# A change to a kernel

A Trainium2 kernel in raw Bass. Each change is traced through the code before it is run; then its result is given, and at the end why.

## The inputs

From the reference program:

~~~python
kernel_name = 'mk_xattn_ffn_d4_seqx_r8_f1ecb8'
~~~

The reference program's inputs, by name, type and shape:

~~~text
x: float32 [16, 64, 512]
ctx_4096: float32 [16, 64, 512]
L0_xattn_Wq: float32 [64, 64]
L0_xattn_bq: float32 [64]
L0_xattn_Wk: float32 [64, 64]
L0_xattn_bk: float32 [64]
L0_xattn_Wv: float32 [64, 64]
L0_xattn_bv: float32 [64]
L0_xattn_Wo: float32 [64, 64]
L0_xattn_bo: float32 [64]
L0_ffn_w_gate: float32 [256, 512]
L0_ffn_s_wgate: float32 [256]
L0_ffn_w_up: float32 [256, 512]
L0_ffn_s_wup: float32 [256]
L0_ffn_w_down: float32 [512, 256]
L0_ffn_s_wdown: float32 [512]
L0_ffn_inv_gate: float32 [512]
L0_ffn_inv_up: float32 [512]
L0_ffn_inv_inter: float32 [256]
L1_xattn_Wq: float32 [512, 4096]
L1_xattn_Wk: float32 [512, 1024]
L1_xattn_Wv: float32 [512, 1024]
L1_xattn_Wo: float32 [4096, 512]
L1_xattn_q_norm_w: float32 [128]
L1_xattn_k_norm_w: float32 [128]
L1_ffn_weight: float32 [512, 512]
L1_ffn_bias: float32 [512]
L2_xattn_Wq: float32 [512, 512]
L2_xattn_Wk: float32 [512, 128]
L2_xattn_Wv: float32 [512, 128]
L2_xattn_Wo: float32 [512, 512]
L2_ffn_A: float32 [64, 16, 512]
L2_ffn_B: float32 [64, 512, 16]
L2_ffn_Wr: float32 [64, 512]
L3_xattn_Wq: float32 [1536, 512]
L3_xattn_Wk: float32 [384, 512]
L3_xattn_Wv: float32 [384, 512]
L3_xattn_Wo: float32 [512, 1536]
L3_ffn_weight_q3: int32 [8192, 32]
L3_ffn_weight_ranges: float16 [8192, 2]
L3_ffn_bias: float16 [512]
~~~

## The kernel

This version passes the check below. Parts that the changes do not touch are left out, as marked.

~~~python
from contextlib import ExitStack
import numpy as np
import concourse.bass as bass
from concourse import mybir
F32 = mybir.dt.float32
F32R = mybir.dt.float32r
BF16 = mybir.dt.bfloat16
F16 = mybir.dt.float16
I32 = mybir.dt.int32
ALU = mybir.AluOpType
ACT = mybir.ActivationFunctionType
AX = mybir.AxisListType.X
ADD, SUB, MUL, MAX, MIN = ALU.add, ALU.subtract, ALU.mult, ALU.max, ALU.min
NT = 8
# ... lines 15 to 19 left out
def view(ap, offset, dims):
    return bass.AP(tensor=ap.tensor, offset=ap.offset + offset, ap=[list(ap.ap[0])] + [list(d) for d in dims])
# ... lines 22 to 25 left out
def pipeline(starts, stages, first=()):
    at = {s: i for i, s in enumerate(starts)}
    ks = sorted(reversed(range(len(stages))), key=lambda k: stages[k][0] not in first)
# ... lines 29 to 40 left out
def stage_order():
    order = []
    def run(steps, *pipes):
        n = 0
        while steps is None or n < steps:
            for k, p in enumerate(pipes):
                got = next(p, None)
# ... lines 48 to 50 left out
                else:
                    order.extend(got)
            n += 1
    def together(stages, *sides):
        for k in range(len(stages) + 1):
            for side, at in sides:
                if at == k:
                    run(1, side)
            if k < len(stages) and stages[k] is not None:
                order.append(stages[k])
    def unit_steps(n, stages):
        for step in range(n + max(late for _, late in stages)):
            yield [(name, step - late) if 0 <= step - late < n else None for name, late in stages]
    def batch_steps(n, stages):
        for step in range(n + max(late for _, late, _ in stages)):
            yield [(name, on(step - late)) for name, late, on in stages
                   if 0 <= step - late < n and on(step - late) is not None]
    def odd(u):
# ... lines 69 to 76 stand in the diff
    l1 = [("l1_q", 0), ("l1_b", 1), ("l1_t", 2), ("l1_k", 0), ("l1_s", 1), ("l1_n", 0), ("l1_z", 1), ("l1_v", 2),
          ("l1_d", 3)]
    f1 = ["f1_stats", "f1_norm", "f1_quant", "f1_wait", "f1_turn", "f1_mm", "l2_stats", "l2_rows", "l2_turn"]
    ffn1 = pipeline([3 * t for t in range(NT)], [(s, None if s == "f1_wait" else every) for s in f1])
    l2_kv = pipeline(range(4), [("l2_kv", every)])
# ... lines 82 to 90 left out
    f3 = ["f3_stats", "f3_rows", "f3_turn", "f3_wait", "f3_mm"]
    ffn3 = pipeline([2 * t + 1 for t in range(NT)], [(s, None if s == "f3_wait" else every) for s in f3])
    order.append(("begin", 0))
    att0, att1 = unit_steps(4 * NT, l0), unit_steps(8 * NT, l1)
    for step in range(4 * NT + 4):
# ... lines 96 to 105 stand in the diff
            order.append(("l0_bias", 0))
# ... lines 107 to 113 stand in the diff
    order.append(("l1_load", 0))
    for _ in range(4):
        together(next(att1), (ffn0, 3), (ffn0, 6), (ffn0, 9))
    order.append(("f1_begin", 0))
    for step, stages in enumerate(att1, 7):
        sides = {64: [(l2_kv, 0)], 65: [(l2_kv, 0), (l2_kv, 3)], 66: [(l2_kv, 0)]}.get(step, [])
        if step < 59:
            together(stages)
        elif step == 59:
            together(stages, (ffn1, 9))
        else:
            together(stages, *sides, (ffn1, 4), (ffn1, 8), (ffn1, 9))
    order.append(("l2_begin", 0))
    for step in range(16 + 6):
        for name, i in next(pipe2):
            if name == "ffn1":
                for k in range(3):
                    if step == 0 and k != 1:
                        order.extend([("l2_q", k), ("l2_q", k + 1)])
                    if step == 1 and k == 0:
                        order.append(("l2_q", 4))
                    run(1, ffn1)
            elif name == "l2_q":
                order.extend((name, j) for j in i)
            else:
                order.append((name, i))
        if 3 <= step < 7:
            order.extend(("f2_split", j) for j in range(2 * step - 6, 2 * step - 4))
        if step == 7:
            order.append(("f2_begin", 0))
        if step == 13:
            order.append(("l3_load", 0))
    order.append(("l3_begin", 0))
    for step, stages in enumerate(pipe2):
        turns = [s for s in stages if s[0] == "l3_turn"]
        order.extend([s for s in stages if s not in turns] + kv.get(step, []) + turns)
        if step == 1:
            order.append(("l3_first", 0))
    order.extend(("l3_q", j) for j in range(4))
    order.append(("l3_main", 0))
    order.extend([("l3_q", 4), ("l3_q", 5), ("l3_keys", 3)])
    for step, stages in enumerate(att3):
# ... lines 156 to 159 left out
        if step < 27:
            together(stages)
        else:
            together(stages, (ffn3, 2), (ffn3, len(stages)))
    run(None, ffn3)
    order.append(("end", 0))
    for t in range(NT):
        k = order.index(("f0_turn", t)) + 1
        k += [s for s, _ in order[k:]].index("l0_weigh" if t < NT - 2 else "l1_k") + 1
        order.insert(k, ("f0_turn_u", t))
# ... lines 170 to 259 left out
        self.bank, self.n = bank, n
# ... lines 261 to 269 left out
PSUM = psum_table()
def layer_norms():
    stats, rows = {}, {}
    for stage, i in ORDER:
        if stage == "l0_norm" and i % 4 == 0:
            stats["l0", i // 4] = len(stats)
        elif stage.endswith("_stats"):
            stats[stage[:2], i] = len(stats)
        if stage == "l0_rows" and i % 4 == 0:
            rows["l0", i // 4] = len(rows)
        elif stage in ("f0_norm", "f1_norm") or stage.endswith("_rows") and stage != "l0_rows":
# ... lines 281 to 289 left out
class Gate:
    def __init__(self, e, own):
        self.e, self.own, self.n, self.met = e, own, 0, {}
    def wait_ge(self, sem, value):
        if value > self.met.get(sem.name, 0):
            self.e.wait_ge(sem, value)
            self.met[sem.name] = value
    def mark(self, ins):
        self.n += 1
        ins.then_inc(self.own, 1)
class PoolGate(Gate):
    def __init__(self, e, own):
        super().__init__(e, own)
# ... lines 303 to 309 left out
def build_program(nc, d, out):
    ctx = ExitStack()
    with ctx:
        def sb(name, shape, dt=F32):
            return ctx.enter_context(nc.sbuf_tensor(name, shape, dt))
        def sem(name):
            return ctx.enter_context(nc.semaphore(name))
        S = Signals()
        full = [sem(f"bank{b}_full") for b in range(8)]
        free = [sem(f"bank{b}_free") for b in range(8)]
        for use in PSUM.values():
            use.full, use.free = full[use.bank], free[use.bank]
# ... lines 322 to 328 stand in the diff
                                        sem("f0_q_inter"))
        S.f0h, S.f0l = sem("f0_high"), sem("f0_low")
        S.x0f, S.cth, S.ctl = sem("f0_x"), sem("ctx_high"), sem("ctx_low")
        S.xh, S.ss, S.v, S.rr = sem("x_high"), sem("l1_squares"), sem("l1_v"), sem("l1_rms")
        S.wkh, S.wkl, S.w2h, S.w2l = sem("w1_high"), sem("w1_low"), sem("w2kv_high"), sem("w2kv_low")
        S.w3h, S.w3l, S.w3kh, S.w3kl = sem("w3_high"), sem("w3_low"), sem("w3kv_high"), sem("w3kv_low")
        S.f3h, S.f3l = sem("f3_high"), sem("f3_low")
        S.wo3h, S.wo3l, S.oh3 = sem("wo3_high"), sem("wo3_low"), sem("l3_out_high")
        S.wqh, S.wql, S.woh, S.wol = sem("wq_high"), sem("wq_low"), sem("wo_high"), sem("wo_low")
        S.m, S.r, S.pn, S.oh = sem("att_max"), sem("att_reciprocal"), sem("att_probs"), sem("att_out_high")
        S.f2h, S.f2l = sem("f2_high"), sem("f2_low")
        S.mx4, S.xb = sem("mxfp4"), sem("x_bias")
        S.kx, S.m2, S.r2, S.p2 = sem("l2_k_masked"), sem("l2_max"), sem("l2_reciprocal"), sem("l2_probs")
        S.e2 = sem("l2_exp")
        S.vx = sem("l2_v_zero")
        S.nm, S.g2, S.w3f = sem("f2_max"), sem("f2_exp"), sem("f3_weight")
# ... lines 345 to 348 left out
        D.w0, D.pad, D.band, D.wo = sem("d_w0"), sem("d_pad"), sem("d_band"), sem("d_wo0")
# ... lines 350 to 357 left out
        def bank(use):
            return banks[use.bank // 2][:, 512 * (use.bank % 2):512 * (use.bank % 2) + 512]
# ... lines 360 to 372 left out
        CXf = [sb(n, [128, 8192])[:, :] for n in ("CXhf", "CXlf")]
        cT, LT = CXf[1], CXf[0]
# ... lines 375 to 413 left out
            def al(n, dt=F32):
                k = n if dt in (F32, I32) else (n + 1) // 2
                a = big[:, pos[0]:pos[0] + k]
                pos[0] += k
                assert pos[0] <= hi <= BIG, (pos[0], hi)
                return a if dt == F32 else a.bitcast(dt)
            return al
        def slots(al, n, size, dt=F32):
            return [al(size, dt) for _ in range(n)]
# ... lines 423 to 426 left out
        def x_tiles(part, c, t, n):
            return view(part, c * 2048 + t * 256 + 64, [[256, n], [1, 128]])
        def x_tile(part, t):
            return view(part, t * 256 + 64, [[2048, 4], [1, 128]])
        def f0_high(k, c, n=1):
            return view((CXh, CXl)[k], c * 2048 + (NT - 2) * 256 + 64, ([[2048, n]] if n > 1 else []) + [[256, 2], [1, 128]])
        def f0_parts(j):
            if j < 4:
                k, c = divmod(j, 2)
                x, y = [w[:, 512 * c:512 * c + 512].rearrange("p (c t n) -> p c t n", c=2, t=2) for w in (wgu[k], (wgl, wul)[k])]
                return x, f0_high(k, 2 * c, 2), y
            c = slice(0, 512) if j == 4 else slice(512, 768)
# ... lines 439 to 445 left out
        def f2_parts(j):
            c = slice(512 * j, 512 * j + 512)
# ... lines 448 to 450 left out
        def ctx_rows(part, c, half):
            return view(part, c * 2048 + half * 1024, [[256, 4], [192, 2], [1, 64]])
        def three(xh, xl, yh, yl):
            return (xh, yh), (xh, yl), (xl, yh)
        def q2_rows(b, rp):
            lo = (b % 2 * 2 + rp) * 2048 + b // 2 * 256 + 64
            return CXf[1][:, lo:lo + 128]
# ... lines 458 to 476 stand in the diff
        s0 = slots(al, 6, 12)
        g0, u0, e0, it0 = al(256), al(256), al(256), al(256, BF16)
        mg, mgp = al(1), al(1)
        xi0 = e0
        al = carve(R0 + 22792, RW)
# ... lines 482 to 484 left out
        al = carve(RW, BIG)
        wq1, w1 = al(2048), al(1024)
        wo1 = [big[:, R1 + 2048:R1 + 4096]] + [big[:, RF:RF + 2048]] * 7
        al = carve(R0, R1)
        sq, ss, rr = slots(al, 2, 128), slots(al, 2, 8), slots(al, 2, 8)
        m1, z1, r1 = slots(al, 2, 4), slots(al, 2, 4), slots(al, 2, 4)
        qn, kn, v1 = slots(al, 2, 512), slots(al, 2, 256), slots(al, 4, 256)
        QT, KT, E1, PT1 = slots(al, 2, 512), slots(al, 2, 256), slots(al, 2, 512), slots(al, 2, 512)
        al = carve(RF + 2048, R0 + 27288)
# ... lines 494 to 496 left out
        am4, s4 = slots(al, 2, 16), slots(al, 2, 16)
        e4, r4, q4, xT4 = al(512), al(512), slots(al, 2, 512, BF16), slots(al, 2, 512, BF16)
        al = carve(RW, BIG)
        w2q, w2kv = al(2048).rearrange("p (c r n) -> p c r n", c=4, r=4), al(1024)
        al = carve(RF, RF + 8)
        km = al(4)
        al = carve(R0, R0 + 9784)
        KX, VXa, sm = slots(al, 2, 256), al(640), slots(al, 6, 512)
        VX = [VXa[:, 128 * k:128 * k + 128] for k in range(5)]
        PT2, O2 = slots(al, 2, 1024), slots(al, 2, 512)
        m2, z2, r2 = slots(al, 4, 8), slots(al, 2, 8), slots(al, 2, 8)
        al = carve(R0 + 12384, R0 + 17504)
        w2o = al(2048).rearrange("p (r n) -> p r n", r=4)
        K2, V2 = al(1024), al(2048)
        al = carve(R0 + 9784, R0 + 12384)
        s5, s51, s52 = slots(al, 2, 64), slots(al, 2, 64), slots(al, 2, 64)
        m51, m52, nm, g5 = slots(al, 2, 8), slots(al, 2, 8), slots(al, 2, 2), slots(al, 2, 64)
        hg, hT = al(1024), al(1024)
        wr = quarters(big[:, R0 + 19040:R0 + 19296])
        al = carve(RF + 8, RW)
        wa = al(4096)
        wb = al(4096).rearrange("p (j n) -> p j n", j=8)
        al = carve(R0, R0 + 8192)
# ... lines 520 to 524 left out
        al = carve(R0 + 28256, RW)
        m3, z3, r3 = slots(al, 2, 4), slots(al, 2, 4), slots(al, 2, 4)
        al = carve(RW, BIG)
        E3, PT3 = slots(al, 2, 512), [al(512), big[:, R0 + 11832:R0 + 12344]]
# ... lines 529 to 531 left out
        mn, mx = [x.bitcast(F16) for x in CXf]
# ... lines 533 to 554 left out
        def xn_user(kind, t):
            if kind == "l0":
                return PSUM["l0_qk", 4 * t, "q"]
# ... lines 558 to 570 left out
        def tensor_program(pe):
# ... lines 572 to 595 left out
            def l0_bias(_):
                p = PSUM["l0_bias", 0, "bo"]
                on.wait_ge(D.wo, 16)
                pe.matmul(bank(p)[:, 0:1], wob, bv0, start=True, stop=True).then_inc(p.full, 1)
            def l0_qk(u):
                t, g = divmod(u, 4)
# ... lines 602 to 604 left out
                p = PSUM["l0_qk", u, "q"]
                on.wait_ge(D.w0, 16)
                rows_made(on, "l0", t)
                on.wait_ge(p.free, p.n)
                pe.matmul(bank(p), wq0, xn[:, XN["l0", t] % 2, :], start=True, stop=True).then_inc(p.full, 1)
                p = PSUM["l0_qk", u, "k"]
# ... lines 611 to 647 stand in the diff
                on.wait_ge(D.ident, 16)
                on.wait_ge(p.free, p.n)
                for i in range(4):
                    a = pe.transpose(bank(p)[:, i * 128:i * 128 + 128], em[u % 3][:, i * 128:i * 128 + 128], ident[:, :])
                a.then_inc(p.full, 1)
            def l0_weigh(u):
                pT, pv = PSUM["l0_turn", u, "T"], PSUM["l0_project", u, "v"]
                on.wait_ge(pT.free, pT.n + 1)
                on.wait_ge(pv.free, pv.n + 1)
# ... lines 657 to 668 stand in the diff
            def l0_out(u):
                for k in range(2):
                    pa = PSUM["l0_weigh", u, k]
                    on.wait_ge(pa.free, pa.n + 1)
# ... lines 673 to 681 stand in the diff
                turn_ints(PSUM["f0_turn", t, "g"], xg0, 4)
            def f0_turn_u(t):
                on.wait_ge(S.qu, t + 1)
                turn_ints(PSUM["f0_turn_u", t, "u"], xu0, 4)
            def f0_gate(t):
# ... lines 687 to 689 left out
                for k, (turned, q, lo) in enumerate(((PSUM["f0_turn", t, "g"], qgT, wgl), (PSUM["f0_turn_u", t, "u"], quT, wul))):
                    on.wait_ge(turned.free, turned.n + 1)
                    for c in range(4):
                        x = q[:, c * 128:c * 128 + 128]
                        pe.matmul(bank(p)[:, 256 * k:256 * k + 256], x, f0_high(k, c), start=(c == 0), stop=False,
                                  skip_group_check=True)
                        a = pe.matmul(bank(p)[:, 256 * k:256 * k + 256], x, lo[:, c * 256:c * 256 + 256],
                                      start=False, stop=(c == 3), skip_group_check=True)
# ... lines 698 to 701 left out
            def f0_down(t):
# ... lines 703 to 707 left out
                pe.matmul(bank(p), x0, wdh[:, 0:512], start=True, stop=False, skip_group_check=True)
                pe.matmul(bank(p), x0, wdl[:, 0:512], start=False, stop=False, skip_group_check=True)
                pe.matmul(bank(p)[:, 0:256], x1, wdh[:, 512:768], start=False, stop=False, skip_group_check=True)
                pe.matmul(bank(p)[:, 0:256], x1, wdl[:, 512:768], start=False, stop=True, skip_group_check=True)
                pe.matmul(bank(p)[:, 256:512], x1.bitcast(F32), wd[:, 768:1024], start=False, stop=True,
                          skip_group_check=True).then_inc(p.full, 1)
            def l1_q(i):
                h, t = divmod(i, NT)
# ... lines 716 to 726 left out
            def l1_k(i):
                h, t = divmod(i, NT)
# ... lines 729 to 731 left out
                for s in range(2):
                    n = 0
                    for c in range(4):
                        on.wait_ge(S.wkl, 2 * h + c // 2 + 1)
                        for x, y in three(CXh, CXl, wkh, wkl):
                            a = pe.matmul(bank(p)[:, s * 256:s * 256 + 256], kv_rows(x, c, 2 * t + s),
                                          y[:, 256 * c:256 * c + 256], start=(n == 0), stop=(n == 11),
                                          skip_group_check=True)
# ... lines 740 to 841 left out
            def l2_s(b):
# ... lines 843 to 845 left out
                halves = [PSUM["l2_s", b, k] for k in range(2)]
# ... lines 847 to 952 left out
            def l3_q(j):
# ... lines 954 to 958 left out
                for n in range(9 * part, 9 * part + 9):
                    k, m = divmod(n, 12)
# ... lines 961 to 969 left out
            def l3_a(i):
                h, t = divmod(i, NT)
# ... lines 972 to 980 left out
                for s in range(2):
                    for k in range(2):
                        c0 = (2 * (t % 4) + s) * 256 + k * 128
                        a = pe.matmul(bank(p)[:, (2 * s + k) * 128:(2 * s + k) * 128 + 128],
                                      Q3[i // 4 % 2][0:96, c0:c0 + 128], k3_rows(2 * t + s, h, 1, slice(0, 96)),
                                      start=(s + k == 0), stop=True, skip_group_check=True)
# ... lines 987 to 989 left out
            def l3_v(i):
                h, t = divmod(i, NT)
# ... lines 992 to 1000 left out
            def f3_mm(t):
# ... lines 1002 to 1006 left out
                for x, y in three(CXh, CXl, w3fh, w3fl):
                    if n == 8:
                        lt_ready("f3", t)
                    for c in range(4):
                        a = pe.matmul(bank(p), x_rows(x, c, t), y[:, 512 * c:512 * c + 512],
# ... lines 1012 to 1018 stand in the diff
                      f2_a=f2_a, f2_h=f2_h, f2_b=f2_b, f2_o=f2_o, l3_keys=l3_keys, l3_values=l3_values, l3_q=l3_q, l3_a=l3_a, l3_t=l3_t,
                      l3_v=l3_v, l3_c=l3_c, f3_mm=f3_mm)
            for stage, i in ORDER:
                if stage in do:
                    do[stage](i)
                elif stage in ("l1_turn", "l2_turn", "f2_turn", "l3_turn", "f3_turn"):
                    turn(stage[:2], i)
        def vector_program(v):
            on = Gate(v, S.dve)
            def x_ready(kind, t):
                if kind == "l0":
# ... lines 1030 to 1032 left out
                else:
                    use = {"f0": ("l0_out", 4 * t + 3, "o"), "f1": ("l1_d", 56 + t, "p"), "l2": ("f1_mm", t, "p"),
# ... lines 1035 to 1105 left out
            def begin(_):
                for k in range(2):
                    v.memset(view(CPt[k], 0, [[520, 2], [1, 8]]), 0.0).then_inc(S.zero, 1)
                v.memset(bandb, 0.0).then_inc(S.zero, 1)
                for k in range(2):
                    for edge in (0, 520):
                        v.memset(view(Kbd[k], edge, [[560, 2], [1, 8]]), 0.0).then_inc(S.zero, 1)
                v.memset(mg, -MAGIC).then_inc(S.zero, 1)
                v.memset(mgp, MAGIC).then_inc(S.zero, 1)
            def l0_bias(_):
# ... lines 1116 to 1119 left out
                v.tensor_tensor(bo0, bo_raw, bank(p)[:, 0:1], ADD).then_inc(p.free, 1)
            def l0_norm(u):
                if u % 4 == 0:
                    stats("l0", u // 4)
            def l0_rows(u):
                if u % 4 == 0:
                    rows("l0", u // 4)
            def l0_scores(u):
                p = PSUM["l0_scores", u, "S"]
                s3, p3 = [x.rearrange("p (g k) -> p g k", k=32) for x in (em[u % 3], bank(p))]
                on.wait_ge(p.full, p.n + 1)
                on.mark(v.tensor_reduce(mx0[u % 2], p3, AX, MAX))
                if u >= 3:
                    turned = PSUM["l0_turn", u - 3, "T"]
                    on.wait_ge(turned.full, turned.n + 1)
                on.wait_ge(S.dve, on.n)
                v.tensor_tensor(s3, p3, bc(mx0[u % 2], 32), SUB).then_inc(p.free, 1)
            def l0_sum(u):
# ... lines 1138 to 1142 left out
            def l0_out(u):
                t, g = divmod(u, 4)
                p, x = PSUM["l0_out", u, "o"], X[:, t, g * 128:g * 128 + 128]
                bo = PSUM["l0_bias", 0, "bo"]
                on.wait_ge(bo.free, bo.n + 1)
# ... lines 1148 to 1406 left out
            do = dict(begin=begin, l0_bias=l0_bias, l0_norm=l0_norm, l0_rows=l0_rows, l0_scores=l0_scores, l0_sum=l0_sum,
                      l0_out=l0_out, f0_split=f0_split, f0_quant=f0_quant, f0_quant_u=f0_quant_u, f0_gate=f0_gate,
# ... lines 1409 to 1412 left out
            for stage, i in ORDER:
                if stage in do:
                    do[stage](i)
# ... lines 1416 to 1421 left out
                elif stage in ("l0_rows", "l1_rows", "f3_rows"):
                    rows(stage[:2], i)
        def scalar_program(a):
            on = Gate(a, S.act)
            def turn(kind, t):
# ... lines 1427 to 1430 left out
                if kind == "f2":
                    a.copy(whole_rows(t), quarters(bank(p)))
                if (kind, t) in SPLIT:
                    a.copy(x_tile(CXh, t), quarters(bank(p))).then_inc(S.xh, 1)
                else:
                    a.copy(x_tile(LT, t), quarters(bank(p))).then_inc(p.free, 1)
# ... lines 1437 to 1443 left out
            def high_parts(hi, raw, n, loaded, n_loaded, high):
                on.wait_ge(loaded, n_loaded)
                for j in range(n):
                    c = slice(512 * j, 512 * j + 512)
                    a.copy(hi[:, c], raw[:, c]).then_inc(high, 1)
            def begin(_):
                a.dma_start(w0, d["w0"]).then_inc(D.w0, 16)
                for r in 0, 64:
                    a.dma_start(band[r:r + 16], d["band"]).then_inc(D.band, 16)
                a.dma_start(pad[0:16], d["pad"]).then_inc(D.pad, 16)
                a.dma_start(wo_raw, d["wo0"]).then_inc(D.wo, 16)
                on.wait_ge(D.band, 32)
                on.wait_ge(S.zero, 3)
                for r in 0, 64:
# ... lines 1458 to 1464 stand in the diff
                p = PSUM["l0_project", u, "v"]
                on.wait_ge(p.full, p.n + 1)
                if u >= 4:
                    w = PSUM["l0_weigh", u - 4, 1]
                    on.wait_ge(w.full, w.n + 1)
                a.copy(VW[u % 4], bank(p)).then_inc(p.free, 1)
            def l0_qk(u):
                t, g = divmod(u, 4)
                if g:
                    return
                p, k = PSUM["l0_qk", u, "q"], PSUM["l0_qk", u, "k"]
                on.wait_ge(p.full, p.n + 1)
                on.wait_ge(D.w0, 16)
                on.wait_ge(S.qx, 4 * (t - 1))
# ... lines 1479 to 1481 left out
                if t >= 2:
                    s = PSUM["l0_scores", 4 * t - 5, "S"]
                    on.wait_ge(s.full, s.n + 1)
                for s in range(2):
                    y = a.activation(K0[t % 2][:, s, 8:520], bank(k), ACT.Identity, bias=bk0[:, s:s + 1],
                                     scale=own[:, s:s + 1])
                y.then_inc(k.free, 1)
            def l0_scores(u):
                p = PSUM["l0_scores", u, "S"]
                on.wait_ge(p.free, p.n + 1)
                a.activation(em[u % 3], em[u % 3], ACT.Exp, scale=8 ** -0.5).then_inc(S.exp0, 1)
            def l0_turn(u):
                p = PSUM["l0_turn", u, "T"]
                on.wait_ge(p.full, p.n + 1)
                if u >= 2:
                    w = PSUM["l0_weigh", u - 2, 1]
                    on.wait_ge(w.full, w.n + 1)
                a.copy(PT0[u % 2], bank(p)).then_inc(p.free, 1)
            def l0_weigh(u):
                if u >= 2:
                    o = PSUM["l0_out", u - 2, "o"]
                    on.wait_ge(o.full, o.n + 1)
# ... lines 1504 to 1510 stand in the diff
                    on.wait_ge(D.ct, 128)
                    a.copy(ctx_rows(CXh, c, half), ctx_rows(cT, c, half)).then_inc(S.cth, 1)
            def to_steps(x, rr_, n, done):
                on.wait_ge(S.qs, n)
                on.wait_ge(S.zero, 9)
                a.activation(x, x, ACT.Identity, bias=mgp, scale=rr_).then_inc(done, 1)
            def f0_split(j):
                x, hi, _ = f0_parts(j)
                on.wait_ge(D.f0, 144)
                a.copy(hi, x).then_inc(S.f0h, 1)
# ... lines 1521 to 1546 left out
            def l1_begin(_):
                read = PSUM["l0_scores", 4 * NT - 1, "S"]
# ... lines 1549 to 1552 left out
            def squares(i, p, first, width):
                on.wait_ge(p.full, p.n + 1)
                for j in range(4 if first == 0 else 2):
                    if first + j or i >= 2:
                        on.wait_ge(S.act, on.n)
                    y = a.activation(sq[i % 2], bank(p)[:, j * width:j * width + 128], ACT.Square,
                                     accum_out=ss[i % 2][:, first + j:first + j + 1])
                    if first + j < 5:
                        on.mark(y)
                return y
            def l1_q(i):
                h, t = divmod(i, NT)
# ... lines 1565 to 1605 left out
            def turn_probs(p, pt, weighed):
# ... lines 1607 to 1609 left out
                a.copy(pt, bank(p)).then_inc(p.free, 1)
# ... lines 1611 to 1626 left out
            def copy_bf16(p, dst):
                on.wait_ge(p.full, p.n + 1)
                a.copy(dst, quarters(bank(p).bitcast(BF16)[:, 0:512])).then_inc(p.free, 1)
# ... lines 1630 to 1685 left out
            def f2_split(j):
# ... lines 1687 to 1689 left out
                a.copy(hi, x).then_inc(S.f2h, 1)
# ... lines 1691 to 1696 left out
            def f2_b(t):
# ... lines 1698 to 1700 left out
                for n in range(2):
                    p = PSUM["f2_b", t, n]
                    on.wait_ge(p.full, p.n + 1)
                    a.copy(hT[:, n * 512:n * 512 + 512], bank(p)).then_inc(p.free, 1)
# ... lines 1705 to 1752 left out
            def l3_c(i):
# ... lines 1754 to 1758 left out
                if 22 <= i < 26:
# ... lines 1760 to 1762 left out
                    a.copy(w3fh[:, 512 * j:512 * j + 512], w3f[:, 512 * j:512 * j + 512]).then_inc(S.f3h, 1)
            do = dict(begin=begin, l0_bias=l0_bias, l0_qk=l0_qk, l0_project=l0_project, l0_scores=l0_scores, l0_turn=l0_turn,
                      l0_weigh=l0_weigh, f0_split=f0_split, f0_quant=f0_quant, f0_quant_u=f0_quant_u, f0_quant2=f0_quant2, f0_turn=f0_turn, f0_turn_u=f0_turn_u, f0_gate=f0_gate, f0_turn2=f0_turn2, l0_ctx=l0_ctx, l1_begin=l1_begin, l1_keys=l1_keys, l1_q=l1_q, l1_k=l1_k,
# ... lines 1766 to 1775 left out
        def pool_program(g):
# ... lines 1777 to 1799 left out
            def l0_bias(_):
                g.dma_start(qw, d["qw"]).then_inc(D.nw, 16)
                g.dma_start(kw, d["kw"]).then_inc(D.nw, 16)
            def l0_norm(u):
# ... lines 1804 to 1807 left out
                C_ = CP[u % 3]
# ... lines 1809 to 1814 left out
                for s in range(2):
                    on.wait_ge(*on.last)
                    g.tensor_copy(view(C_[64 * s:64 * s + 64], s * 32, [[128, 4], [64, 2], [1, 32]]),
                                  view(cn[64 * s:64 * s + 64], k * 128, [[32, 4], [16, 2], [1, 32]])).then_inc(*on.to(S.cp))
            def l0_mask(u):
# ... lines 1820 to 1827 left out
                g.tensor_tensor(
# ... lines 1829 to 1831 left out
                    hm.unsqueeze(1).unsqueeze(3).broadcast_to([128, 8, 4, 16]), MUL).then_inc(*on.to(S.qx))
            def l0_sum(u):
# ... lines 1834 to 1863 left out
            def l0_ctx(u):
# ... lines 1865 to 1949 left out
            do = dict(begin=begin, l0_bias=l0_bias, l0_norm=l0_norm, l0_mask=l0_mask, l0_sum=l0_sum, l0_ctx=l0_ctx, f0_norm=f0_norm,
# ... lines 1951 to 1957 left out
        def sync_program(s):
# ... lines 1959 to 1984 left out
            def l0_norm(u):
# ... lines 1986 to 1989 left out
                on.wait_ge(S.cp, 8 * t)
# ... lines 1991 to 2077 left out
            def l3_c(i):
                h, t = divmod(i, NT)
# ... lines 2080 to 2082 left out
                j, part = divmod(i - 2, 4)
# ... lines 2084 to 2102 left out
            do = dict(begin=begin, l0_norm=l0_norm, l1_begin=l1_begin, l1_keys=l1_keys, l1_load=l1_load, l1_k=l1_k, l1_d=l1_d, f1_begin=f1_begin,
                      l2_begin=l2_begin, f2_begin=f2_begin, l3_load=l3_load, l3_first=l3_first, l3_keys=l3_keys, l3_main=l3_main,
                      l3_q=l3_q, l3_v=l3_v, l3_c=l3_c, end=end)
            for stage, i in ORDER:
                if stage in do:
                    do[stage](i)
# ... lines 2109 to 2115 left out
def host_layout(i):
    c = np.ascontiguousarray
    m = {}
    x, ctx = i["x"], i["ctx_4096"]
    m["x"] = x.reshape(8, 128, 512)
    m["cn"] = c(ctx.reshape(8, 128, 512).transpose(1, 0, 2))
    m["cT"] = c(ctx.reshape(8, 2, 64, 4, 128).transpose(4, 3, 1, 0, 2))
    m["ident"] = np.eye(128, dtype=np.float32)
    def diag(w):
        z = np.zeros((128, 128), np.float32)
# ... lines 2126 to 2139 stand in the diff
        m["pad"][b, 128 + 64 + 32 * b + 24:128 + 64 + 32 * b + 32] = -1.0
        m["pad"][b, 256:384] = np.where(order // 64 == b, np.tile(i["L0_xattn_bv"], 2)[order], 0.0)
    def rep(a, dt=np.float32):
        return np.tile(np.asarray(a)[None, :], (128, 1))
    def rows(w, k):
        return c(w.reshape(k, 128, -1).transpose(1, 0, 2))
    m["wg"] = rows(i["L0_ffn_w_gate"].T, 4).reshape(128, 1024)
    m["wu"] = rows(i["L0_ffn_w_up"].T, 4).reshape(128, 1024)
    m["wd"] = rows(i["L0_ffn_w_down"].T, 2).reshape(128, 1024)
# ... lines 2149 to 2151 left out
    w1 = np.zeros((8, 128, 5120), np.float32)
    for h in range(8):
        a = np.concatenate([i["L1_xattn_Wk"][:, h * 128:h * 128 + 128], i["L1_xattn_Wv"][:, h * 128:h * 128 + 128]], 1)
        w1[h, :, :2048] = rows(i["L1_xattn_Wq"][:, h * 512:h * 512 + 512], 4).reshape(128, 2048)
        w1[h, :, 2048:3072] = rows(a, 4).reshape(128, 1024)
        w1[h, :, 3072:] = rows(i["L1_xattn_Wo"][h * 512:h * 512 + 512], 4).reshape(128, 2048)
# ... lines 2158 to 2162 left out
    m["w2q"] = c(rows(i["L2_xattn_Wq"], 4).reshape(128, 4, 8, 4, 16).transpose(0, 1, 3, 2, 4))
    m["w2q"] = m["w2q"].reshape(128, 4, 4, 128)
    m["w2kv"] = rows(np.concatenate([i["L2_xattn_Wk"], i["L2_xattn_Wv"]], 1), 4).reshape(128, 1024)
    m["w2o"] = c(i["L2_xattn_Wo"].reshape(8, 4, 16, 512).transpose(0, 2, 1, 3).reshape(128, 4, 512))
    g = np.arange(128) // 16
    m["km"] = (g[:, None] % 4 == np.arange(4)[None, :]).astype(np.float32)
    m["wr"] = rows(i["L2_ffn_Wr"].T, 4).reshape(128, 256)
    m["wa"] = rows(i["L2_ffn_A"].reshape(1024, 512).T, 4).reshape(128, 4096)
    m["wb"] = rows(i["L2_ffn_B"].transpose(0, 2, 1).reshape(1024, 512), 8)
    packed = np.concatenate([np.r_[96 * k:96 * k + 96, 288 + 32 * k:320 + 32 * k] for k in range(3)])
    m["w3kv"] = np.concatenate([rows(i["L3_xattn_Wk"][packed].T, 4).reshape(128, 1536),
                                rows(i["L3_xattn_Wv"].T, 4).reshape(128, 1536)], 1)
    w3 = np.zeros((4, 128, 3072), np.float32)
    for h in range(4):
        w3[h, :, :1536] = rows(i["L3_xattn_Wq"][h * 384 + packed].T, 4).reshape(128, 1536)
        w3[h, :, 1536:] = rows(i["L3_xattn_Wo"][:, h * 384 + packed].T, 3).reshape(128, 1536)
    m["w3"] = w3
    m["q3"] = rows(i["L3_ffn_weight_q3"].reshape(512, 512).T, 4).reshape(128, 2048)
    rg = i["L3_ffn_weight_ranges"].reshape(512, 16, 2)
    for k, n in (("mn", 0), ("mx", 1)):
        m[k] = rows(np.repeat(rg[:, :, n].T, 32, axis=0), 4).reshape(128, 4, 2, 2, 128).transpose(0, 1, 3, 2, 4)
    m["b3"] = rep(i["L3_ffn_bias"])
    q, k = np.arange(16)[:, None], np.arange(32)[None, :]
    inside = np.where((k >= q) & (k <= q + 15), 0.0, NEG)
    m["band"] = np.concatenate([p[None, :] % 16 == q, np.tile(inside, 16)], 1).astype(np.float32)
    return m
def kernel(**inputs):
    import concourse.bacc as bacc
    from concourse.bass_utils import run_bass_kernel_spmd
    arrays = {k: np.ascontiguousarray(v) for k, v in host_layout({k: np.asarray(v) for k, v in inputs.items()}).items()}
# ... lines 2193 to 2199 left out
~~~

## The check

Each version is built for the chip and then run in the instruction-level simulator with its race detector on. The run must end, and the outputs must be finite and agree with the reference within bounds. A version can fail by a data race, a semaphore race, a deadlock, NaN or inf, wrong values, a read of memory that it has not written, or a refusal by the build. The simulator fills memory that was never written with NaN and refuses most reads of bytes that still belong to an earlier tile.

## Change 1, to the kernel above

~~~diff
--- before.py
+++ after.py
@@ -69,8 +69,8 @@
         return u // 2 if u % 2 else None
     def queries_at(u):
         return [u + 3] if 2 <= u < 13 else None
-    l0 = [("l0_mask", 2), ("l0_rows", 1), ("l0_out", 7), ("l0_sum", 4), ("l0_ctx", 7), ("l0_weigh", 6), ("l0_turn", 5),
-          ("l0_scores", 3), ("l0_project", 2), ("l0_norm", 0), ("l0_qk", 1)]
+    l0 = [("l0_mask", 2), ("l0_rows", 1), ("l0_out", 7), ("l0_sum", 4), ("l0_ctx", 7), ("l0_weigh", 6), ("l0_half", 3),
+          ("l0_turn", 5), ("l0_second", 3), ("l0_scores", 3), ("l0_project", 2), ("l0_norm", 0), ("l0_qk", 1)]
     f0 = ["f0_stats", "f0_norm", "f0_quant", "f0_quant_u", "f0_turn", "f0_gate", "f0_silu", "f0_quant2", "f0_turn2",
           "f0_down", "l1_stats", "l1_rows", "l1_turn"]
     ffn0 = pipeline([8 * t + 21 for t in range(NT)], [(s, every) for s in f0])
@@ -96,10 +96,10 @@
         if step == 4 * NT + 1:
             order.append(("l1_keys", 0))
         if step == 4 * NT + 3:
-            together(next(att0), (ffn0, 7), (ffn0, 9))
+            together(next(att0), (ffn0, 9), (ffn0, 11))
             order.insert(order.index(("f0_down", 5)) + 1, ("l1_begin", 0))
         else:
-            together(next(att0), (ffn0, 7), (ffn0, 9))
+            together(next(att0), (ffn0, 9), (ffn0, 11))
         if 6 <= step < 9:
             order.extend([("f0_split", 2 * step - 12), ("f0_split", 2 * step - 11)])
         if step == 5:
@@ -107,7 +107,7 @@
     late = iter(())
     for step in range(3):
         first, second = next(att0), next(att1)
-        together(first[:7], (late, 6), (ffn0, 7))
+        together(first[:9], (late, 7), (ffn0, 9))
         if step == 0:
             late = iter([[second.pop(5)]])
         together(second, (ffn0, 1))
@@ -322,7 +322,7 @@
         S.dve, S.act, S.pool = sem("dve_step"), sem("act_step"), sem("pool_step")
         S.mv, S.rstd, S.xn, S.xa = sem("ln_stats"), sem("ln_rstd"), sem("ln_rows"), sem("ln_rows_act")
         S.zero, S.zp, S.two = sem("dve_constants"), sem("pool_constants"), sem("l0_wo_masked")
-        S.cp, S.qx, S.band = sem("l0_windows"), sem("l0_q_masked"), sem("l0_band")
+        S.cp, S.qx, S.band, S.half0 = sem("l0_windows"), sem("l0_q_masked"), sem("l0_band"), sem("l0_first_half")
         S.exp0, S.rc0, S.pn0 = sem("l0_exp"), sem("l0_reciprocal"), sem("l0_probs")
         S.mg, S.qs, S.qg, S.qu = sem("f0_smoothed"), sem("f0_step"), sem("f0_q_gate"), sem("f0_q_up")
         S.sg, S.sx, S.it, S.mi, S.qi = (sem("f0_gate"), sem("f0_exp"), sem("f0_inter"), sem("f0_inter_smoothed"),
@@ -458,19 +458,19 @@
         al = carve(R0, R0 + 6456)
         Kbd, qs, em, PT0 = slots(al, 2, 2 * 560), slots(al, 2, 512), slots(al, 3, 512), slots(al, 2, 512)
         K0 = [b.rearrange("p (b n) -> p b n", b=2) for b in Kbd]
-        wo0 = al(4 * 128).rearrange("p (h n) -> p h n", h=4)
+        wo0 = al(2 * 128).rearrange("p (h n) -> p h n", h=2)
         bo0 = al(1)
         mx0, su0, rc0 = slots(al, 2, 16), slots(al, 2, 16), slots(al, 2, 16)
         al = carve(R1, R1 + 6144)
-        Qx, VW, AV = slots(al, 2, 512), slots(al, 4, 512), slots(al, 2, 512)
+        Qx, VW, AV = slots(al, 2, 512), slots(al, 4, 512), slots(al, 2, 256)
         al = carve(R1 + 6144, R1 + 10240)
         CPt, CP = slots(al, 2, 528), slots(al, 3, 512)
         w0 = al(393)
         wq0, wk0, wv0 = w0[:, 0:128], w0[:, 128:256], w0[:, 256:384]
         bq0, bk0, hm, own = w0[:, 384:385], w0[:, 385:387], w0[:, 387:391], w0[:, 391:393]
         pad, bandb = al(384), al(640, BF16)
-        wo_raw, band = CXf[0][:, 64:198], CXf[0][:, 2048:2688]
-        wob, bv0, hmo, bo_raw = wo_raw[:, 0:128], wo_raw[:, 128:129], wo_raw[:, 129:133], wo_raw[:, 133:134]
+        wo_raw, band = CXf[0][:, 64:196], CXf[0][:, 2048:2688]
+        wob, bv0, hmo, bo_raw = wo_raw[:, 0:128], wo_raw[:, 128:129], wo_raw[:, 129:131], wo_raw[:, 131:132]
         al = carve(RF, R0 + 22788)
         xb0, xg0, xu0 = al(512, BF16), al(512), al(512)
         al(1024)
@@ -611,37 +611,73 @@
                 on.wait_ge(d_cn, n_cn)
                 on.wait_ge(p.free, p.n)
                 pe.matmul(bank(p), wk0, cn[:, 8:520], start=True, stop=True).then_inc(p.full, 1)
+            halves = slice(0, 64), slice(64, 128)
+            def pad_values(u):
+                g, p = u % 4, PSUM["l0_project", u, "v"]
+                return pe.matmul(bank(p)[:, g * 128:g * 128 + 128], pad[0:16, g // 3 * 128:g // 3 * 128 + 128],
+                                 pad[0:16, 256:384], start=False, stop=True, skip_group_check=True)
+            def values(u, k, rows_, keys, first):
+                n = rows_ * 8
+                return pe.matmul(view(bank(PSUM["l0_project", u, "v"])[halves[keys]], k * 128 + n, [[16, 8], [1, 8]]),
+                                 CP[u % 3][halves[rows_], k * 128 + keys * 64:k * 128 + keys * 64 + 64],
+                                 view(wv0[halves[rows_]], n, [[16, 8], [1, 8]]), start=first, stop=True,
+                                 skip_group_check=True)
+            def scores(u, i, rows_, out_):
+                t, g = divmod(u, 4)
+                return pe.matmul(bank(PSUM["l0_scores", u, "S"])[halves[out_], i * 64:i * 64 + 64],
+                                 Qx[u % 2][halves[rows_], i * 64:i * 64 + 64],
+                                 view(K0[t % 2][halves[rows_]], (8 * g + i) * 16, [[560, 2], [1, 32]]), start=False,
+                                 stop=True, skip_group_check=True)
             def l0_project(u):
-                t, g = divmod(u, 4)
+                if u:
+                    return
                 on.wait_ge(D.w0, 16)
                 on.wait_ge(D.pad, 16)
                 p = PSUM["l0_project", u, "v"]
-                C_ = CP[u % 3]
                 on.wait_ge(S.cp, 2 * u + 2)
                 on.wait_ge(p.free, p.n)
                 for k in range(4):
-                    a = pe.matmul(bank(p)[:, k * 128:k * 128 + 128], C_[:, k * 128:k * 128 + 128], wv0,
-                                  start=(k == 0), stop=True, skip_group_check=True)
-                if g in (0, 3):
-                    a = pe.matmul(bank(p)[:, g * 128:g * 128 + 128], pad[0:16, g // 3 * 128:g // 3 * 128 + 128],
-                                  pad[0:16, 256:384], start=False, stop=True, skip_group_check=True)
-                a.then_inc(p.full, 1)
-            def l0_scores(u):
+                    pe.matmul(bank(p)[:, k * 128:k * 128 + 128], CP[u % 3][:, k * 128:k * 128 + 128], wv0,
+                              start=(k == 0), stop=True, skip_group_check=True)
+                pad_values(u).then_inc(p.full, 1)
+            def l0_half(u):
                 t, g = divmod(u, 4)
                 p, k = PSUM["l0_scores", u, "S"], PSUM["l0_qk", 4 * t, "k"]
                 on.wait_ge(S.qx, u + 1)
                 on.wait_ge(k.free, k.n + 1)
                 on.wait_ge(S.band, 2)
                 on.wait_ge(p.free, p.n)
-                halves = slice(0, 64), slice(64, 128)
                 for r in halves:
                     pe.matmul(bank(p)[r], bandb[r, 0:64], bandb[r, 128:640], start=True, stop=False, skip_group_check=True)
-                for i in range(8):
-                    for r in halves:
-                        a = pe.matmul(bank(p)[r, i * 64:i * 64 + 64], Qx[u % 2][r, i * 64:i * 64 + 64],
-                                      view(K0[t % 2][r], (8 * g + i) * 16, [[560, 2], [1, 32]]), start=False,
-                                      stop=True, skip_group_check=True)
-                a.then_inc(p.full, 1)
+                if u + 1 < 4 * NT:
+                    v = PSUM["l0_project", u + 1, "v"]
+                    on.wait_ge(S.cp, 2 * u + 4)
+                    on.wait_ge(v.free, v.n)
+                for i in range(4):
+                    for r in range(2):
+                        a = scores(u, i, r, r)
+                        if i == 3:
+                            a.then_inc(S.half0, 1)
+                    for r in range(2):
+                        if u + 1 < 4 * NT:
+                            a = values(u + 1, i, r, 1 - r, i == 0)
+                            if i == 3:
+                                a.then_inc(S.half0, 1)
+            def l0_second(u):
+                p = PSUM["l0_scores", u, "S"]
+                on.wait_ge(S.half0, 4 * u + (4 if u + 1 < 4 * NT else 2))
+                for i in range(4):
+                    for r in range(2):
+                        a = scores(u, 4 + i, r, 1 - r)
+                    if i == 3:
+                        a.then_inc(p.full, 1)
+                    for r in range(2):
+                        if u + 1 < 4 * NT:
+                            a = values(u + 1, i, r, r, False)
+                if u + 1 < 4 * NT:
+                    if (u + 1) % 4 in (0, 3):
+                        a = pad_values(u + 1)
+                    a.then_inc(PSUM["l0_project", u + 1, "v"].full, 1)
             def l0_turn(u):
                 p = PSUM["l0_turn", u, "T"]
                 on.wait_ge(S.pn0, u + 1)
@@ -657,12 +693,12 @@
                 p0, p1 = PSUM["l0_weigh", u, 0], PSUM["l0_weigh", u, 1]
                 on.wait_ge(p0.free, p0.n)
                 on.wait_ge(p1.free, p1.n)
-                halves = slice(0, 64), slice(64, 128)
                 for j in range(4):
                     for p, r in zip((p0, p1), halves):
-                        for c in halves:
-                            k = slice(j * 128 + c.start, j * 128 + c.stop)
-                            a = pe.matmul(bank(p)[c, j * 64:j * 64 + 64], VW[u % 4][r, k], PT0[u % 2][r, k],
+                        for h in range(4):
+                            c = j * 128 + 32 * ((h + j // 2 * 2) % 4)
+                            a = pe.matmul(bank(p)[32 * h:32 * h + 32, j * 32:j * 32 + 32],
+                                          VW[u % 4][r, j * 128 + 32 * h:j * 128 + 32 * h + 32], PT0[u % 2][r, c:c + 32],
                                           start=(j == 0), stop=True, skip_group_check=True)
                         if j == 3:
                             a.then_inc(p.full, 1)
@@ -673,9 +709,9 @@
                 on.wait_ge(S.two, 1)
                 p = PSUM["l0_out", u, "o"]
                 on.wait_ge(p.free, p.n)
-                for h in range(4):
+                for h in range(2):
                     a = pe.matmul(bank(p)[:, 0:128], wo0[:, h, :],
-                                  view(AV[u % 2], h * 16, [[64, 4], [256, 2], [1, 16]]), start=(h == 0), stop=(h == 3))
+                                  view(AV[u % 2], h * 16, [[32, 4], [128, 2], [1, 16]]), start=(h == 0), stop=(h == 1))
                 a.then_inc(p.full, 1)
             def f0_turn(t):
                 on.wait_ge(S.qg, t + 1)
@@ -1012,7 +1048,7 @@
                                       start=(n == 0), stop=(n == 11))
                         n += 1
                 a.then_inc(p.full, 1)
-            do = dict(l0_bias=l0_bias, l0_qk=l0_qk, l0_project=l0_project, l0_scores=l0_scores, l0_turn=l0_turn,
+            do = dict(l0_bias=l0_bias, l0_qk=l0_qk, l0_project=l0_project, l0_half=l0_half, l0_second=l0_second, l0_turn=l0_turn,
                       l0_weigh=l0_weigh, l0_out=l0_out, f0_turn=f0_turn, f0_turn_u=f0_turn_u, f0_gate=f0_gate, f0_turn2=f0_turn2, f0_down=f0_down,
                       l1_q=l1_q, l1_k=l1_k, l1_b=l1_b, l1_s=l1_s, l1_t=l1_t, l1_v=l1_v, l1_d=l1_d, f1_turn=f1_turn, f1_mm=f1_mm,
                       l2_kv=l2_kv, l2_q=l2_q, l2_a=l2_a, l2_s=l2_s, l2_t=l2_t, l2_v=l2_v, l2_c=l2_c,
@@ -1458,7 +1494,7 @@
                     a.copy(bandb[r:r + 16], band[r:r + 16]).then_inc(S.band, 1)
             def l0_bias(_):
                 on.wait_ge(D.wo, 16)
-                for h in range(4):
+                for h in range(2):
                     y = a.activation(wo0[:, h, :], wob, ACT.Copy, scale=hmo[:, h:h + 1])
                 y.then_inc(S.two, 1)
             def l0_project(u):
@@ -1504,7 +1540,7 @@
                 for h in range(2):
                     p = PSUM["l0_weigh", u, h]
                     on.wait_ge(p.full, p.n + 1)
-                    a.copy(AV[u % 2][:, h * 256:h * 256 + 256], bank(p)[:, 0:256]).then_inc(p.free, 1)
+                    a.copy(AV[u % 2][:, h * 128:h * 128 + 128], bank(p)[:, 0:128]).then_inc(p.free, 1)
             def l0_ctx(u):
                 if 8 <= u < 16:
                     c, half = divmod(u - 8, 2)
@@ -2126,14 +2162,15 @@
         z[:64, :64] = w
         z[64:, 64:] = w
         return z
-    order = np.arange(128).reshape(2, 2, 32).transpose(1, 0, 2).reshape(128)
+    order = np.arange(128).reshape(2, 8, 8).transpose(1, 0, 2).reshape(128)
     p = np.arange(128)
     bq, bk, bv, bo = [np.tile(i[f"L0_xattn_b{n}"], 2)[:, None] for n in "qkvo"]
-    heads = ((p[:, None] % 32) // 8 == np.arange(4)[None, :]).astype(np.float32)
-    own = (p[:, None] // 32 % 2 == np.arange(2)[None, :]).astype(np.float32)
+    heads = ((p[:, None] % 64) // 16 == np.arange(4)[None, :]).astype(np.float32)
+    own = (p[:, None] // 8 % 2 == np.arange(2)[None, :]).astype(np.float32)
     m["w0"] = np.concatenate([diag(i["L0_xattn_Wq"].T)[:, order], diag(i["L0_xattn_Wk"].T)[:, order],
                               diag(i["L0_xattn_Wv"].T)[:, order], bq[order], np.where(own > 0, bk[order], 0), heads, own], 1)
-    m["wo0"] = np.concatenate([diag(i["L0_xattn_Wo"].T)[order], bv[order], heads, bo], 1)
+    pairs = (p[:, None] // 16 % 2 == np.arange(2)[None, :]).astype(np.float32)
+    m["wo0"] = np.concatenate([diag(i["L0_xattn_Wo"].T)[order], bv[order], pairs, bo], 1)
     m["pad"] = np.zeros((16, 384), np.float32)
     for b in range(2):
         m["pad"][b, 32 * b:32 * b + 8] = -1.0
~~~

### Trace

1. Hunks in order.
- The `l0` list gains `("l0_half", 3)` and `("l0_second", 3)`; insertion indices move from 7/9 to 9/11 and from 6/7 to 7/9, and `first[:7]` becomes `first[:9]`.
- New semaphore `S.half0`.
- `wo0` shrinks to 2×128 and `AV` to 2×256; `wo_raw` goes from 134 to 132 columns.
- PE: `l0_project` runs only for u=0; `l0_half` and `l0_second` issue scores(u) and values(u+1) as 64×64 tiles.
- `l0_weigh` uses 32-column tiles, and `l0_out` has two terms.
- ACT: two masked copies of Wo; the AV copy is 128 wide.
- Host: new `order`, `heads`, `own`, `pairs`.

2. Layout. New `order[16a+8b+c] = 64b+8a+c`, so partition p holds head a=p//16 and batch b=p//8%2. `heads` uses (p%64)//16, the head within the 64-row half. `own` uses p//8%2. Both fit. w0 width is 384+1+2+4+2=393, as allocated. wo0 width is 128+1+2+1=132, matching slice 64:196 and the sub-slices 129:131 and 131:132. The declaration of `d["wo0"]` is in lines left out.

3. Is each V element formed exactly once? `values(u,k,rows_,keys)` takes input rows of batch `rows_`, 64 key columns, and output columns 16a+8·rows_+c. `diag` makes the other batch's columns zero, so a K=64 product equals the former K=128 one. `l0_half` does (rows 0, keys 1) and (1,0); `l0_second` does (0,0) and (1,1). All four combinations appear for k=0..3, covering every column once.

4. Start bits for V. In `l0_half`, i=0 has start=True: r=0 clears quadrants 2,3 and r=1 clears quadrants 0,1. In partitions 0-63, half writes the batch-1 columns and second the batch-0 columns, whose bits are clear, so start=False overwrites. No later start occurs in that use. The Trainium skill's PSUM page gives bits per quadrant × column, and the column sets are disjoint. `pad_values` then finds its 128 columns all set and adds.

5. Scores. Band matmuls start=True on both halves and set all 512 columns. Half-stage scores i=0..3 put head group r in half r; second-stage windows 4..7 put group r in half 1-r and add onto band. Band values are the same for both halves since the mask depends on p%16 only. Softmax works per row and per 32 columns, so flipped halves do not matter there.

6. Weigh. PT0 column block m of transpose block j holds head pair m for j=0,1 and pair (m+2)%4 for j=2,3. Code: `c = j*128 + 32*((h + j//2*2) % 4)`. For h=1, j=3 it picks block 3, which holds pair (3+2)%4=1: correct. V columns `j*128+32h` are pair h. Output quadrant h, columns j*32..j*32+31; each quadrant has its start at j=0. The two row halves write different banks p0, p1.

7. Out. AV column = parity*128 + j*32 + hh*16 + q. The view `h*16, [[32,4],[128,2],[1,16]]` walks (j, parity, q), which is window 2j+parity in token order. The `pairs` mask p//16%2==hh keeps matching heads only. Batch b sums only its own keys, because V is formed from the batch-separated windows. ACT fills 128+128 columns of AV, all that is read.

8. Can two row tiles hit one bank × quadrant together? In half, the S bank gets row tile r into half r, and V gets row tile r into half 1-r. In second, both swap. Between them stands `on.wait_ge(S.half0, 4*u + 4)`. Counts: four increments per u, so 4 at u=0 and 64 at u=15; before u=31 there are 124, then only two more, and the wait is 4·31+2=126. Every wait needs all increments issued so far, so no other set meets it. The crossing closes.

9. `pad_values(u+1)` for g=0 or 3 follows `values(...,3,1,1)`. The latter reads rows 64-127 into partitions 64-127; pad reads rows 0-15 and writes all partitions of the same bank. Nothing waits between. Is it a row-tile collision? The skill's measured collision is for different row tiles of one tiling mode; here 64×64 is followed by a 32-row by 128-column shape, another mode. The skill does not state overlap across modes. Matmuls complete in order, so the add lands after; this stays a residual risk.

10. Full signals. S `full` is on scores r=1, i=3 of second; V `full` is on the last values or pad. The TensorE page says matmuls complete in program order, so one increment covers the earlier tiles. Qx, CP and K0 reuse keyed on these is therefore still guarded; K0 at t waits S(4t-5), which is its last reader. The reuse waits of Pool are in lines left out.

11. Deadlock. half(u) at step u+3 waits S.cp≥2u+4 (window u+1, Pool step u+1), S.qx≥u+1 (mask, step u+2), and the frees of earlier S and V uses. DVE scores(u-1) needs T(u-4).full, which PE issued at step u+1. ACT project(u) at step u+2 needs V(u).full from second(u-1) at step u+2. No cycle. At u=0, V(0) comes from `l0_project(0)` at step 2 with its pad, and V(1) from half(0) and second(0). At u=31 the values are skipped.

12. Does bank numbering follow the old stage positions? ffn0's first side now runs after `l0_second` but before the `l0_scores` marker. If an f0 use shared the S or V bank, its n could precede a PE use issued earlier. `psum_table` is in lines left out, so this cannot be settled; no printed line shows such sharing.

13. Tail and space. Steps 36-38 hold only stages with lateness 5 or more; half and second are already done at step 34, so `first[:9]` drops nothing. The late insert still lands before turn. mx0/su0/rc0 move from R0+6337 to R0+6081, still inside PT1[1] (5944-6456). AV ends earlier, inside the old range. Removed project waits on D.w0 and D.pad hold since u=0, and `S.two` still guards wo0.

14. Weighing: permutation, start bits, tile pairing and counts agree. The riskiest new access is the swap of row tiles on the S and V banks, closed by the `S.half0` wait. The unwaited pad matmul and the unseen bank table remain. A pass is forecast.

Verdict before the run: it passes the check (chance of passing: 76 in 100).

### Result

The version passed the check.

## Why change 1 passed

A near version failed with a data race:

~~~text
PsumBankConflict: PSUM bank conflict (core 0): PE WRITE(pb0) and the earlier PE WRITE(pb0) both use PSUM bank 0, partitions 64-95, and nothing orders them: the earlier instruction is PE instruction #23 and engine PE is only synchronized with PE instructions through #7. PSUM collision: two Tensor Engine matmuls from different row tiles (stationary operands at SBUF partitions 64 and 0, tiling mode 64x64) write the same PSUM bank quadrant (partitions 64-127 and 64-127) without ordering. The PE array runs different row tiles of one tiling mode concurrently; on trn2 this is NRT error 1004 (PSUM_COLLISION) at 4 or more fp32 columns per matmul and silently wrong sums at 1-2 columns.
[cut]
~~~

From that version to this one:

~~~diff
--- before.py
+++ after.py
@@ -323,5 +323,5 @@
         S.mv, S.rstd, S.xn, S.xa = sem("ln_stats"), sem("ln_rstd"), sem("ln_rows"), sem("ln_rows_act")
         S.zero, S.zp, S.two = sem("dve_constants"), sem("pool_constants"), sem("l0_wo_masked")
-        S.cp, S.qx, S.band = sem("l0_windows"), sem("l0_q_masked"), sem("l0_band")
+        S.cp, S.qx, S.band, S.half0 = sem("l0_windows"), sem("l0_q_masked"), sem("l0_band"), sem("l0_first_half")
         S.exp0, S.rc0, S.pn0 = sem("l0_exp"), sem("l0_reciprocal"), sem("l0_probs")
         S.mg, S.qs, S.qg, S.qu = sem("f0_smoothed"), sem("f0_step"), sem("f0_q_gate"), sem("f0_q_up")
@@ -656,10 +656,15 @@
                 for i in range(4):
                     for r in range(2):
-                        scores(u, i, r, r)
+                        a = scores(u, i, r, r)
+                        if i == 3:
+                            a.then_inc(S.half0, 1)
                     for r in range(2):
                         if u + 1 < 4 * NT:
-                            values(u + 1, i, r, 1 - r, i == 0)
+                            a = values(u + 1, i, r, 1 - r, i == 0)
+                            if i == 3:
+                                a.then_inc(S.half0, 1)
             def l0_second(u):
                 p = PSUM["l0_scores", u, "S"]
+                on.wait_ge(S.half0, 4 * u + (4 if u + 1 < 4 * NT else 2))
                 for i in range(4):
                     for r in range(2):
~~~

The rule comes from the message and agrees with the PSUM page: two matmuls from different row tiles of one tiling mode must not write one bank quadrant unordered.

`l0_half` calls `scores(u, i, r, r)` and `values(u + 1, i, r, 1 - r, i == 0)`; `l0_second` calls `scores(u, 4 + i, r, 1 - r)` and `values(u + 1, i, r, r, False)`. So each half of both banks changes from one row tile to the other between the stages. Within a stage each row tile of these 64x64 matmuls keeps its own half of a bank.

The near version crossed that point with no wait. Its message names stationary operands at partitions 64 and 0, mode 64x64, both writing partitions 64-127 of bank 0. It does not name the pair, but only the S pair fits: the V bank is bank 2.

The passing version increments `S.half0` at `i == 3` in each of the four streams, and PE waits before the second stage: 4 at u=0, 124 at u=30, 126 at u=31. Each target needs every increment issued so far. The TensorE page says matmuls complete in program order, so each stream's last matmul covers its earlier ones.

The trace in hindsight. The forecast was right. Step 8 decided it: it found the swap and the `S.half0` wait, and its counts 4, 64, 124 and 126 recount correctly. Step 9's doubt, row tile 64 of `values(u + 1, 3, 1, 1, False)` followed by `pad_values` on the same bank, is settled only for the simulator; on the chip it is not run, and the PSUM page limits its measured collision to one tiling mode while its quoted guide sets no such limit. Step 12 rested on the left-out `psum_table`, and step 10's Qx and CP reuse on left-out Pool waits; the pass shows no failure there.

To carry over. When 64x64 matmuls are paired so that row tiles exchange output halves of a PSUM bank, check that at the exchange PE has an explicit drain or waits on completion increments covering every earlier stream.
